# A change to a kernel

A Trainium2 kernel in raw Bass. Each change is traced through the code before it is run; then its result is given, and at the end why.

## The inputs

From the reference program:

~~~python
kernel_name = 'mk_seq_postln_d1_jaxref_r8_20844c'
_drawn_inputs = setup_inputs
def setup_inputs(seed: int=0):
    np.random.seed(seed)
    _w = jnp.asarray
    def _L0_attn_setup():
        import jax, jax.numpy as jnp
        import numpy as np
        HEADS = 16
        SEGS = 8
        def _rotate_half(x):
            x1, x2 = jnp.split(x, 2, axis=-1)
            return jnp.concatenate([-x2, x1], axis=-1)
        def _split_heads(t, h):
            b, n, dim = t.shape
            d = dim // h
            return t.reshape(b, n, h, d).transpose(0, 2, 1, 3).reshape(b * h, n, d)
        def _merge_heads(t, b, h):
            c, n, d = t.shape
            return t.reshape(b, h, n, d).transpose(0, 2, 1, 3).reshape(b, n, h * d)
        key = jax.random.key(seed)
        ks = jax.random.split(key, 5)
        b, n, dim = (2, 512, 128)
        x = jax.random.normal(ks[0], (b, n, dim), dtype=jnp.float32)
        w = lambda k: jax.random.normal(k, (dim, dim), dtype=jnp.float32) * 0.02
        return {'x': x, 'Wq': w(ks[1]), 'Wkv': w(ks[2]), 'Wo': w(ks[3]), 'bo': jnp.zeros((dim,), jnp.float32), 'Wo0': w(ks[4]), 'bo0': jnp.zeros((dim,), jnp.float32)}
    _L0_attn_in = _L0_attn_setup()
    def _L0_ffn_setup():
        import jax, jax.numpy as jnp
        import numpy as np
        B, S, H, F, E = (4, 256, 128, 512, 8)
        key = jax.random.key(seed)
        ks = jax.random.split(key, 8)
        s = 1.0 / np.sqrt(H)
        sf = 1.0 / np.sqrt(F)
        return {'x': jax.random.normal(ks[0], (B, S, H), jnp.float32), 'wr': jax.random.uniform(ks[1], (H, E), jnp.float32, -s, s), 'br': jax.random.uniform(ks[2], (E,), jnp.float32, -s, s), 'w1': jax.random.uniform(ks[3], (E, H, F), jnp.float32, -s, s), 'b1': jax.random.uniform(ks[4], (E, F), jnp.float32, -s, s), 'w2': jax.random.uniform(ks[5], (E, F, H), jnp.float32, -sf, sf), 'b2': jax.random.uniform(ks[6], (E, H), jnp.float32, -sf, sf)}
    _L0_ffn_in = _L0_ffn_setup()
    _d = {'L0_attn_x': _L0_attn_in['x'], 'L0_attn_Wq': _L0_attn_in['Wq'], 'L0_attn_Wkv': _L0_attn_in['Wkv'], 'L0_attn_Wo': _L0_attn_in['Wo'], 'L0_attn_bo': _L0_attn_in['bo'], 'L0_attn_Wo0': _L0_attn_in['Wo0'], 'L0_attn_bo0': _L0_attn_in['bo0'], 'L0_ffn_wr': _L0_ffn_in['wr'], 'L0_ffn_br': _L0_ffn_in['br'], 'L0_ffn_w1': _L0_ffn_in['w1'], 'L0_ffn_b1': _L0_ffn_in['b1'], 'L0_ffn_w2': _L0_ffn_in['w2'], 'L0_ffn_b2': _L0_ffn_in['b2']}
    _x0 = _d['L0_attn_x']
    _d['L0_attn_x'] = jax.random.normal(jax.random.fold_in(jax.random.key(seed), 1), (32, 256, 128), dtype=_x0.dtype)
    del _x0
    return _d
def setup_inputs(seed=0):
    import zlib
    import numpy as np
    out = dict(_drawn_inputs(seed))
    spreads = {'L0_attn_bo': (0.0, 0.1), 'L0_attn_bo0': (0.0, 0.1)}
    factors = {'L0_attn_Wq': 8.0,
     'L0_attn_Wkv': 2.697,
     'L0_attn_Wo': 2.929,
     'L0_attn_Wo0': 5.347,
     'L0_ffn_b1': 3.136}
    for name, (base, spread) in spreads.items():
        noise = np.random.default_rng([zlib.crc32(name.encode()), seed]).standard_normal(out[name].shape)
        drawn = base * np.exp(spread * noise) if base else spread * noise
        out[name] = jnp.asarray(drawn.astype(out[name].dtype))
    for name, factor in factors.items():
        out[name] = (out[name] * factor).astype(out[name].dtype)
    return out
~~~

## The kernel

This version passes the check below. Parts that the changes do not touch are left out, as marked.

~~~python
from contextlib import ExitStack
import numpy as np
import concourse.bass as bass
from concourse import mybir
F32 = mybir.dt.float32
BF16 = mybir.dt.bfloat16
I32 = mybir.dt.int32
ACT = mybir.ActivationFunctionType
ALU = mybir.AluOpType
AX = mybir.AxisListType
P = 128
BATCHES, SEQ, DIM = 32, 256, 128
HEADS, HD = 16, 8
SEG = 32
WIN = 2 * SEG
UNITS = BATCHES * SEQ // P
TOKENS = BATCHES * SEQ
EXPERTS, FF = 8, 512
CH = FF // P
ROW = DIM + 4
REGION = TOKENS + P
TILES = 72
RING = 8
MASKED = -1e30
EPS = 1e-5
SCALE = float(HD) ** -0.5
CF = {}
CB = {}
def _layout(table, widths):
    at = 0
    for name, w in widths:
# ... lines 32 to 38 stand in the diff
    f = np.zeros((P, NF), np.float32)
    b = np.zeros((P, NB), np.float32)
    def put(a, table, name, v):
        lo, hi = table[name]
        a[:, lo:hi] = np.broadcast_to(v, (P, hi - lo))
    p = np.arange(P)
    put(f, CF, "ident", np.eye(P))
    inv_freq = (np.float32(1.0) / np.float32(10000.0) ** (np.arange(0, HD, 2, dtype=np.float32) / np.float32(HD)))
    angle = np.arange(SEQ, dtype=np.float32)[:, None] * inv_freq.astype(np.float32)[None, :]
    angle = np.concatenate([angle, angle], axis=-1).astype(np.float32)
# ... lines 49 to 54 stand in the diff
    heads = np.zeros((P, 2, P), np.float32)
    for n in range(32):
        pair, h = n // HEADS, n % HEADS
        heads[n, pair, h * HD:(h + 1) * HD] = 1.0
    put(f, CF, "heads", heads.reshape(P, -1))
    put(f, CF, "tok", p[:, None] + P * np.arange(4)[None])
    put(f, CF, "rev", 8.0 - np.arange(8)[None])
    put(f, CF, "first", REGION * np.arange(8)[None])
    put(f, CF, "part", p[:, None])
    put(f, CF, "half", -0.5)
    put(f, CF, "upto", 128.0 * np.arange(64)[None])
    e = np.arange(8)
    put(f, CF, "before", (e[None, :] <= e[:, None]).reshape(1, 64))
    put(f, CF, "tile", np.arange(TILES)[None])
    put(b, CB, "ident", np.eye(P))
    mask = np.zeros((P, 2, HEADS, SEG), np.float32)
    block, query = p // SEG % 2, p % SEG
    key = np.arange(SEG)
    causal = (block[:, None] == 1) & (key[None, :] > query[:, None])
    mask += np.where(causal, MASKED, 0.0)[:, None, None, :]
    mask[:SEG, 0] = MASKED
    put(b, CB, "mask", mask.reshape(P, -1))
    pick = np.zeros((4, 32, 2, HEADS, SEG), np.float32)
    for pair in range(2):
        for h in range(HEADS):
            pick[:3, pair * HEADS + h, pair, h] = 1.0
    put(b, CB, "pick", pick.reshape(P, -1))
    put(b, CB, "below", p[:, None] < p[None, :])
    put(b, CB, "ones", 1.0)
    return f, b.astype(mybir.dt.np(BF16))
def layer(nc, x, wq, wkv, wo, bo, wo0, bo0, wr, br, w1, b1, w2, b2, cf, cb, out):
    ctx = ExitStack()
    with ctx:
# ... lines 88 to 91 left out
        def sem(name):
            return ctx.enter_context(nc.semaphore(name))
        routed = nc.dram_tensor("routed_rows", [EXPERTS * REGION + P, ROW], F32).ap()
        x_rows = x.rearrange("b (c p) d -> b p c d", p=P)
        out_rows = out.rearrange("b n d -> (b n) d")
        cf_sb, cb_sb = sb("cf_sb", [P, NF]), sb("cb_sb", [P, NB], BF16)
        wq_sb, wkv_sb, wo_sb, wo0_sb = (sb(n, [P, P]) for n in ("wq_sb", "wkv_sb", "wo_sb", "wo0_sb"))
# ... lines 99 to 101 left out
        w1_sb = sb("w1_sb", [P, EXPERTS * FF])
        w2_sb = sb("w2_sb", [P, EXPERTS * CH * P])
        bias_in = sb("bias_in", [EXPERTS, FF + P])
        bias_rest = sb("bias_rest", [EXPERTS, 2, FF + P])
        bias_part = sb("bias_part", [EXPERTS, 3, FF + P], BF16)
        bias3 = sb("bias3", [3, EXPERTS, FF + P], BF16)
        def cfs(name, rows=P):
            lo, hi = CF[name]
            return cf_sb[0:rows, lo:hi]
        def cbs(name, rows=P):
            lo, hi = CB[name]
            return cb_sb[0:rows, lo:hi]
        ident, ident_b = cfs("ident"), cbs("ident")
# ... lines 115 to 118 left out
        xT = sb("xT", [P, 2, SEQ])
        k_cos, k_sin, q_cos, q_sin = (sb(n, [P, SEQ]) for n in ("k_cos", "k_sin", "q_cos", "q_sin"))
        qT = sb("qT", [P, 2, SEQ])
        kv_win = sb("kv_win", [P, 2, 8, 2, SEG])
        k_own = sb("k_own", [P, 2, HEADS, SEQ])
        V_STEP = 4 * P + 2 * HD
# ... lines 125 to 151 left out
        pad = sb("pad", [P, ROW])
        pad_at, pad_i = sb("pad_at", [P, 8]), sb("pad_i", [P, 8], I32)
# ... lines 154 to 172 left out
        weights_in, experts_in, biases_in, bias_parts_in = sem("weights_in"), sem("experts_in"), sem("biases_in"), sem("bias_parts_in")
        x_loaded = [sem(f"x_loaded{i}") for i in range(2)]
        setup_dve, setup_pool = sem("setup_dve"), sem("setup_pool")
        xT_made, xT_ready = sem("xT_made"), sem("xT_ready")
        k_made, k_turned, k_ready = sem("k_made"), sem("k_turned"), sem("k_ready")
        k_own_ready = [sem(f"k_own_ready{i}") for i in range(2)]
        q_made, q_turned, q_ready = sem("q_made"), sem("q_turned"), sem("q_ready")
        v_made, v_ready = sem("v_made"), sem("v_ready")
        x_bias_ready = sem("x_bias_ready")
        k_own_zero, rot_made, projection_read = (sem(n) for n in ("k_own_zero", "rot_made", "projection_read"))
        scores_made, max_ready, max_turned = sem("scores_made"), sem("max_ready"), sem("max_turned")
        neg_ready, part1_ready, part2_ready, max_parts_ready = (
            sem(n) for n in ("neg_ready", "part1_ready", "part2_ready", "max_parts_ready"))
        shifted, prob_ready, prob_t_ready = sem("shifted"), sem("prob_ready"), sem("prob_t_ready")
        tree_step, key_sum_ready, total_made, inverse_ready, inverse_wide, inverse_copied = (
            sem(n) for n in ("tree_step", "key_sum_ready", "total_made", "inverse_ready", "inverse_wide", "inverse_copied"))
        values_made, headed_ready = sem("values_made"), sem("headed_ready")
        attn_made, resid_ready, stats_ready, mv_ready, veps_ready, inv_ready, rstd_ready = (
            sem(n) for n in ("attn_made", "resid_ready", "stats_ready", "mv_ready", "veps_ready", "inv_ready", "rstd_ready"))
        row_ready, x1T_made, x1T_ready, route_made = sem("row_ready"), sem("x1T_made"), sem("x1T_ready"), sem("route_made")
        score_ready, top_ready, at_top_ready, keyed_ready, ktop_ready, chosen_ready = (
            sem(n) for n in ("score_ready", "top_ready", "at_top_ready", "keyed_ready", "ktop_ready", "chosen_ready"))
        rank_made, place8_ready, place_prod_ready, place_ready, place_i_ready, base_ready = (
            sem(n) for n in ("rank_made", "place8_ready", "place_prod_ready", "place_ready", "place_i_ready", "base_ready"))
        token_set = sem("token_set")
        row_out = [sem(f"row_out{i}") for i in range(4)]
        table_step, table_ready, pad_at_ready, pads_out = sem("table_step"), sem("table_ready"), sem("pad_at_ready"), sem("pads_out")
        rows_loaded = [sem(f"rows_loaded{i}") for i in range(RING)]
        rowsT_made, rowsT_ready, hid_made, hid_ready, hidT_made, hidT_ready, y_made = (
            sem(n) for n in ("rowsT_made", "rowsT_ready", "hid_made", "hid_ready", "hidT_made", "hidT_ready", "y_made"))
        sum2_ready, stats2_ready, mv2_ready, veps2_ready, rstd2_ready, done_ready, token_ready = (
            sem(n) for n in ("sum2_ready", "stats2_ready", "mv2_ready", "veps2_ready", "rstd2_ready", "done_ready", "token_ready"))
        tile_out = [sem(f"tile_out{i}") for i in range(RING)]
        WEIGHTS = 16 * 11
        def held(eng, count):
            return count if isinstance(count, int) else eng.compute_val(count)
        def settled(eng):
            eng.wait_ge(setup_pool, 1)
        def unit_loop(eng, slot):
            for k in range(12):
                slot(k, k // 4 * 2, k, k, k % 4)
            with eng.Fori(0, (UNITS - 16) // 8) as r:
                for half in range(2):
                    k0, b0 = eng.snap(r * 8 + (12 + 4 * half)), eng.snap(r * 4 + (6 + 2 * half))
                    for j in range(4):
                        slot(k0 + j, b0, 12, UNITS - 5, j)
            for j in range(4):
                k = UNITS - 4 + j
                slot(k, UNITS // 2 - 2, k, k, j)
# ... lines 222 to 233 left out
        def _(sp):
            sp.dma_start(cf_sb[:, :], cf).then_inc(weights_in, 16)
            sp.dma_start(x_in[:, 0], x_rows[0]).then_inc(x_loaded[0], 16)
            sp.dma_start(wq_sb[:, :], wq).then_inc(weights_in, 16)
            sp.dma_start(wkv_sb[:, :], wkv).then_inc(weights_in, 16)
            sp.dma_start(x_in[:, 1], x_rows[1]).then_inc(x_loaded[1], 16)
            sp.dma_start(cb_sb[:, :], cb).then_inc(weights_in, 16)
            sp.dma_start(wo_sb[:, :], wo).then_inc(weights_in, 16)
            sp.dma_start(wo0_sb[:, :], wo0).then_inc(weights_in, 16)
            sp.dma_start(wr_sb[:, :], wr).then_inc(weights_in, 16)
            sp.dma_start(br_sb[:, :], br.partition_broadcast(P)).then_inc(weights_in, 16)
            sp.dma_start(bo_sb[:, 1], bo.partition_broadcast(P)).then_inc(weights_in, 16)
            sp.dma_start(bo_sb[SEG:P, 0], bo.partition_broadcast(P - SEG)).then_inc(weights_in, 16)
            sp.dma_start(bo_sb[0:SEG, 0], bo0.partition_broadcast(SEG)).then_inc(weights_in, 16)
            sp.dma_start(bias_in[:, 0:FF], b1).then_inc(biases_in, 16)
            sp.dma_start(bias_in[:, FF:], b2).then_inc(biases_in, 16)
# ... lines 250 to 259 stand in the diff
                sp.dma_start(x_in[:, par], x_rows[bass.ds(batch, 1)].rearrange("b p c d -> (b p) c d")
                             if not isinstance(batch, int) else x_rows[batch]).then_inc(x_loaded[par], 16)
            def spread_k(batch, par):
                sp.wait_ge(k_ready, batch + 1)
                for h in range(HEADS):
# ... lines 265 to 277 stand in the diff
            sp.wait_ge(pads_out, 16 * (EXPERTS + 1))
            def slot(t, r, lo, hi, j):
                if lo >= RING:
                    sp.wait_ge(sum2_ready, t - (RING - 1))
                    sp.wait_ge(token_ready, t - (RING - 1))
                at = sp.value_load(tile_row_i[0:1, bass.ds(t, 1)], min_val=0, max_val=EXPERTS * REGION)
                sp.dma_start(rows_in[:, j], routed[bass.ds(at, P), :]).then_inc(rows_loaded[j], 16)
            tile_loop(sp, slot)
            for i in range(RING):
                sp.wait_ge(tile_out[i], 16 * (TILES // RING))
        @block.tensor
        def _(pe):
            def turn_x(batch, par):
                pe.wait_ge(x_loaded[par], (batch // 2 + 1) * 16 if isinstance(batch, int) else batch * 8 + (8 if par else 16))
                for c in range(2):
                    mm = pe.transpose(B6[:, c * P:(c + 1) * P], x_in[:, par, c], ident)
                mm.then_inc(xT_made, 1)
            def project(batch, par, w, made):
                pe.wait_ge(xT_ready, batch + 1)
                pe.matmul(B6[:, 0:SEQ], w[:, :], xT[:, par], start=True, stop=True).then_inc(made, 1)
            def turn_v(batch, par):
                pe.wait_ge(k_ready, batch + 1)
                for pair in range(4):
                    mm = pe.transpose(B6[:, pair * P:(pair + 1) * P],
                                      kv_win[:, par, 2 * pair:2 * pair + 2].rearrange("p s b k -> p (s b k)"), ident)
                mm.then_inc(v_made, 1)
            def masks(c):
                for pair in range(2):
                    pe.matmul(S[:, 2 * c + pair], ident_b, mask[:, min(c + pair, 1)], start=True, stop=False, skip_group_check=True)
            def scores(c, par, pair):
                for s2 in range(2):
                    for blk in range(2):
# ... lines 310 to 313 left out
                        mm = pe.matmul(S[quad:quad + 32, 2 * c + pair], qT[:, par, SEG * s:SEG * s + SEG],
                                       k_own[:, par, :, SEG * (s - 1 + blk):SEG * (s + blk)],
# ... lines 316 to 319 left out
                for pair in range(2):
                    mm = pe.matmul(S[:, 2 * c + pair], max_part[:, ring], pick[:, pair], start=False, stop=True,
                                   skip_group_check=True)
                mm.then_inc(shifted, 1)
            def slot(k, b, lo, hi, j):
                c, par = j % 2, j // 2
                nv, nx, nq = b + j // 2 + 1, b + j // 2 + 2, b + (j + 3) // 2
                prep_v = j % 2 == 0 and hi // 2 + 1 < BATCHES
                prep_x = j % 2 == 0 and hi // 2 + 2 < BATCHES
                prep_q = j % 2 == 1 and (hi + 3) // 2 < BATCHES
                pe.wait_ge(max_parts_ready, k + 1)
                shift(c, c)
                if lo >= 1:
                    if lo >= 5 and j % 2:
                        pe.wait_ge(base_ready, b + (j - 1) // 2 - 1)
                    spread_inverse(k - 1)
                if prep_v and lo >= 4:
# ... lines 337 to 342 stand in the diff
                        settled(pe)
                        pe.wait_ge(q_ready, batches)
                        pe.wait_ge(k_own_ready[(j + 1) // 2 % 2], spread)
                    scores((c + 1) % 2, (j + 1) // 2 % 2, 0)
                if lo >= 4 and j % 2 == 0:
                    pe.wait_ge(inverse_copied, k)
                    route(b + j // 2 - 2)
                if prep_x:
                    pe.wait_ge(v_ready, nv + 1)
# ... lines 352 to 359 stand in the diff
                    project(nx, j // 2 % 2, wkv_sb, k_made)
                if hi + 2 < UNITS:
                    pe.wait_ge(prob_ready, k + 1)
                    masks(c)
                if hi + 1 < UNITS:
                    if prep_x or prep_q:
                        pe.wait_ge(projection_read, k + 5)
                    elif prep_v:
                        pe.wait_ge(v_ready, nv + 1)
                    if lo >= 3 and j % 2:
                        turn_rows_of_pair(b + (j + 1) // 2 - 2, (j + 1) % 4)
                    turn_maxima(k + 1, (c + 1) % 2)
                values(k, b, lo, j)
                if lo >= 1:
                    pe.wait_ge(resid_ready, k)
# ... lines 375 to 380 stand in the diff
            def turn_rows_of_pair(m, ring):
                pe.wait_ge(row_ready, 2 * m + 2)
                for i in range(2):
                    mm = pe.transpose(B6[:, P * (i + 1):P * (i + 2)], row[:, ring + i, 0:P], ident)
                mm.then_inc(x1T_made, 1)
            def route(m):
                pe.wait_ge(x1T_ready, m + 1)
                for i in range(2):
                    mm = pe.matmul(B7[:, P + 8 * i:P + 8 * i + 8], x1T[:, i], wr_sb[:, :], start=True, stop=True)
                mm.then_inc(route_made, 1)
            def totals(u):
                pe.wait_ge(key_sum_ready, u + 1)
                pe.matmul(B7[0:32, P:P + WIN], key_sum[:, :], cfs("pairs"), start=True, stop=True).then_inc(total_made, 1)
            def spread_inverse(u):
                pe.wait_ge(inverse_ready, u + 1)
                for pair in range(2):
                    mm = pe.matmul(B7[:, 64 * pair:64 * pair + 64], cfs("heads", 32)[:, pair * P:(pair + 1) * P], inverse[:, :],
                                   start=True, stop=True)
                mm.then_inc(inverse_wide, 1)
            def values(k, b, lo, j):
# ... lines 401 to 408 left out
                for s2 in range(2):
                    rows = slice(64 * s2, 64 * s2 + 64)
                    for pair in range(2):
                        for a in range(2):
                            for g in range(4):
                                v_at = (V_STEP - 2 * HD) * a + P * (2 * c + pair) + 32 * g
# ... lines 415 to 419 left out
            def output(u, c, scored):
# ... lines 421 to 426 left out
                if c == 0:
                    for h in range(2):
                        mm = pe.matmul(B7[0:SEG, 0:P], headed[:, c, h, 0:SEG], wo0_own[:, h], start=(h == 0), stop=(h == 1))
# ... lines 430 to 438 left out
            pe.wait_ge(setup_dve, 1)
            turn_x(0, 0)
            project(0, 0, wkv_sb, k_made)
# ... lines 442 to 444 left out
            project(0, 0, wq_sb, q_made)
            masks(0)
            masks(1)
# ... lines 448 to 450 left out
            project(1, 1, wkv_sb, k_made)
            pe.wait_ge(k_own_ready[0], 16 * HEADS)
# ... lines 453 to 456 left out
            project(1, 1, wq_sb, q_made)
# ... lines 458 to 460 left out
            last = UNITS - 1
            pe.wait_ge(base_ready, UNITS // 2 - 2)
            spread_inverse(last)
            pe.wait_ge(inverse_copied, UNITS)
            output(last, 1, None)
            for m in (UNITS // 2 - 2, UNITS // 2 - 1):
                turn_rows_of_pair(m, m % 2 * 2)
                if m == UNITS // 2 - 2:
                    pe.wait_ge(resid_ready, UNITS)
# ... lines 470 to 474 left out
            def turn_rows(t, r, tlo, j):
# ... lines 476 to 478 left out
                pe.transpose(B6[:, 0:P], rows_in[:, j, 0:P], ident).then_inc(rowsT_made, 1)
            def first_product(t, tlo, j):
                e = pe.value_load(tile_e_i[0:1, bass.ds(t, 1)], min_val=0, max_val=EXPERTS - 1)
# ... lines 482 to 484 left out
                pe.matmul(S[:, j % 2], ones3, b13[:, bass.ds(e * (FF + P), FF)], start=True, stop=False)
                pe.matmul(S[:, j % 2], rowsT[:, j % 2], w1_sb[:, bass.ds(e * FF, FF)], start=False, stop=True).then_inc(hid_made, 1)
            def turn_hidden(t, tlo, j):
# ... lines 488 to 490 left out
                for c in range(CH):
                    mm = pe.transpose(S[:, 2 + j % 2, c * P:(c + 1) * P], hid[:, j % 2, c * P:(c + 1) * P], ident)
                mm.then_inc(hidT_made, 1)
            def second_product(t, tlo, j):
                e = pe.value_load(tile_e_i[0:1, bass.ds(t, 1)], min_val=0, max_val=EXPERTS - 1)
# ... lines 496 to 498 left out
                pe.matmul(O[:, j % 2, 0:P], ones3, b13[:, bass.ds(e * (FF + P) + FF, P)], start=True, stop=False)
                for c in range(CH):
                    mm = pe.matmul(O[:, j % 2, 0:P], hidT[:, j % 2, c * P:(c + 1) * P],
                                   w2_sb[:, bass.ds(e * (CH * P) + c * P, P)], start=False, stop=(c == CH - 1))
                mm.then_inc(y_made, 1)
            b13 = bias3[:, :, :].rearrange("a e n -> a (e n)")
            pe.wait_ge(table_ready, 1)
            pe.wait_ge(bias_parts_in, 48)
            pe.wait_ge(experts_in, 32)
            turn_rows(0, 0, 0, 0)
            pe.wait_ge(rowsT_ready, 1)
            turn_rows(1, 0, 1, 1)
            first_product(0, 0, 0)
            def tile_slot(t, r, lo, hi, j):
                if hi + 2 < TILES:
                    turn_rows(t + 2, r + (j + 2) // RING, lo + 2, (j + 2) % RING)
                if hi + 1 < TILES:
                    first_product(t + 1, lo + 1, (j + 1) % RING)
                if lo >= 1:
                    second_product(t - 1, lo - 1, (j - 1) % RING)
                turn_hidden(t, lo, j)
            tile_loop(pe, tile_slot)
# ... lines 521 to 543 stand in the diff
                    dve.wait_ge(free, batch)
                dve.tensor_tensor(by_sin[:, :], B6[:, 0:SEQ], cfs("sin"), ALU.mult).then_inc(rot_made, 1)
                dve.tensor_tensor(by_cos[:, :], B6[:, 0:SEQ], cfs("cos"), ALU.mult).then_inc(projection_read, 1)
            def swap_halves(by_sin, turned, turns):
                turns = held(dve, turns)
                settled(dve)
                dve.wait_ge(rot_made, turns)
                dve.stream_shuffle(by_sin[:, :], by_sin[:, :], [i ^ (HD // 2) for i in range(32)]).then_inc(turned, 1)
            def row_maximum(u, c):
                dve.wait_ge(scores_made, u + 1)
                dve.tensor_reduce(row_max[:, c], S[:, 2 * c:2 * c + 2].rearrange("p a (g k) -> p (a g) k", k=SEG),
                                  AX.X, ALU.max).then_inc(max_ready, 1)
            def max_parts(k, c):
                dst = max_part[:, c].rearrange("m (s b i) -> m s b i", s=2, b=2)
                def by_segment(a):
                    return a[:, :].rearrange("m (s i) -> m s i", s=2)
                def wide(a):
                    return by_segment(a).unsqueeze(2).to_broadcast([32, 2, 2, SEG])
                dve.wait_ge(max_turned, k + 1)
                dve.tensor_reduce(by_segment(neg_max), B6[0:32, 0:P].rearrange("m (s b i) -> m s i b", s=2, b=2),
                                  AX.X, ALU.max, negate=True).then_inc(neg_ready, 1)
                if not isinstance(k, int) or k >= 2:
                    deviation(k - 2, c)
                dve.wait_ge(neg_ready, k + 1)
                dve.tensor_copy(dst[0:32], wide(neg_max)).then_inc(part1_ready, 1)
                dve.wait_ge(part1_ready, k + 1)
                dve.tensor_tensor(by_segment(rest1), by_segment(neg_max), dst[0:32, :, 0], ALU.subtract)
                dve.tensor_tensor(by_segment(part2), by_segment(neg_max), dst[0:32, :, 0], ALU.subtract).then_inc(part2_ready, 1)
                dve.tensor_tensor(dst[32:64], wide(neg_max), dst[0:32], ALU.subtract)
                dve.wait_ge(part2_ready, k + 1)
                dve.tensor_tensor(dst[64:96], wide(rest1), wide(part2), ALU.subtract).then_inc(max_parts_ready, 1)
            def invert(u):
                dve.wait_ge(total_made, u + 1)
                dve.reciprocal(inverse[:, :], B7[0:32, P:P + WIN]).then_inc(inverse_ready, 1)
            def divide(u, c):
                dve.wait_ge(inverse_copied, u + 1)
                dve.wait_ge(values_made, u + 1)
                dve.tensor_tensor(headed[:, c].rearrange("p h (r s i) -> p s (h r) i", r=2, s=2),
                                  O[:, :, 0:P].rearrange("p s (q i) -> p s q i", i=SEG),
                                  inverse_sb[:, :, :].rearrange("p h (r s i) -> p s (h r) i", r=2, s=2),
                                  ALU.mult).then_inc(headed_ready, 1)
# ... lines 585 to 598 left out
            def key_experts(m):
                dve.wait_ge(at_top_ready, m + 1)
                dve.tensor_tensor(keyed[:, :, :], at_top[:, :, :], both(cfs("rev")), ALU.mult).then_inc(keyed_ready, 1)
# ... lines 602 to 604 left out
            def one_hot(m):
                dve.wait_ge(ktop_ready, m + 1)
                dve.tensor_tensor(chosen[:, :, :], both(cfs("rev")), all8(ktop), ALU.is_equal).then_inc(chosen_ready, 1)
# ... lines 608 to 627 left out
            def pick_places(m):
                dve.wait_ge(place8_ready, m + 1)
                dve.tensor_tensor(place_prod[:, :, :], place8[:, :, :], chosen[:, :, :], ALU.mult).then_inc(place_prod_ready, 1)
# ... lines 631 to 642 left out
            def slot(k, b, lo, hi, j):
                c = j % 2
                o = (c + 1) % 2
                nv, nx, nq = b + j // 2 + 1, b + j // 2 + 2, b + (j + 3) // 2
                prep_v = j % 2 == 0 and hi // 2 + 1 < BATCHES
                prep_x = j % 2 == 0 and hi // 2 + 2 < BATCHES
                prep_q = j % 2 == 1 and (hi + 3) // 2 < BATCHES
# ... lines 650 to 667 left out
                if hi + 1 < UNITS:
# ... lines 669 to 671 left out
                if prep_x:
                    turn(nx, k_made, k_ready, k_cos, k_sin, 2)
                if prep_q:
                    turn(nq, q_made, q_ready, q_cos, q_sin, 2)
                if m is not None:
                    find_top(m)
                if lo >= 1:
                    add_residual.batch = b + (j - 1) // 2
                    add_residual(k - 1, o, (j - 1) % 4)
                if m is not None:
                    key_experts(m)
                if prep_x:
                    swap_halves(k_sin, k_turned, k + 5)
                if prep_q:
                    swap_halves(q_sin, q_turned, k + 5)
                if m is not None:
                    top_key(m)
                if lo >= 1:
                    deviation_parts(k - 1, o)
                if m is not None:
                    one_hot(m)
            turn(0, k_made, k_ready, k_cos, k_sin, 0)
# ... lines 694 to 699 stand in the diff
            turn(1, q_made, q_ready, q_cos, q_sin, 1)
            swap_halves(q_sin, q_turned, 4)
            unit_loop(dve, slot)
            last = UNITS - 1
            def choose_and_place(m):
                for step in (add_score, top_score, find_top, key_experts, top_key, one_hot):
                    step(m)
                add_places(m, m % 2)
                pick_places(m)
                sum_places(m)
                positions.sent = 16 * (m // 2)
                positions(m, m % 2 * 2)
            deviation(last - 1, 0)
            invert(last)
            divide(last, 1)
            add_residual.batch = BATCHES - 1
# ... lines 716 to 721 stand in the diff
            fill = base[:, 1]
            dve.tensor_scalar(pad_at[:, :], fill, cfs("part"), None, ALU.add).then_inc(table_step, 1)
            dve.tensor_tensor(count8[:, :], fill[0:1], cfs("first", 1), ALU.subtract).then_inc(table_step, 1)
            dve.wait_ge(table_step, 2)
            dve.tensor_copy(pad_i[:, :], pad_at[:, :]).then_inc(pad_at_ready, 1)
            dve.tensor_tensor(over[:, :, :], count8[:, :].unsqueeze(2).to_broadcast([1, 8, 64]),
                              cfs("upto", 1).unsqueeze(1).to_broadcast([1, 8, 64]), ALU.is_gt).then_inc(table_step, 1)
            dve.wait_ge(table_step, 3)
            dve.tensor_reduce(tiles8[:, :], over[:, :, :], AX.X, ALU.add).then_inc(table_step, 1)
            dve.wait_ge(table_step, 4)
            dve.tensor_tensor(cum_prod[:, :, :], tiles8[:, :].unsqueeze(1).to_broadcast([1, 8, 8]),
                              cfs("before", 1).rearrange("p (a b) -> p a b", a=8), ALU.mult).then_inc(table_step, 1)
            dve.tensor_scalar(jump8[:, :], tiles8[:, :], -float(P), float(REGION), ALU.mult, ALU.add).then_inc(table_step, 1)
            dve.wait_ge(table_step, 6)
            dve.tensor_reduce(cum8[:, :], cum_prod[:, :, :], AX.X, ALU.add).then_inc(table_step, 1)
            dve.wait_ge(table_step, 7)
            dve.tensor_tensor(past[:, :, :], cfs("tile", 1).unsqueeze(2).to_broadcast([1, TILES, 8]),
                              cum8[:, :].unsqueeze(1).to_broadcast([1, TILES, 8]), ALU.is_ge).then_inc(table_step, 1)
            dve.wait_ge(table_step, 8)
            dve.tensor_tensor(past_jump[:, :, :], past[:, :, :], jump8[:, :].unsqueeze(1).to_broadcast([1, TILES, 8]),
                              ALU.mult).then_inc(table_step, 1)
# ... lines 743 to 745 left out
            dve.tensor_scalar(tile_e_i[:, :], tile_e[:, :], float(EXPERTS - 1), None, ALU.min).then_inc(table_step, 1)
            dve.wait_ge(table_step, 12)
            dve.scalar_tensor_tensor(out=tile_row[:, :], in0=cfs("tile", 1), scalar=float(P), in1=tile_j[:, :],
                                     op0=ALU.mult, op1=ALU.add).then_inc(table_step, 1)
            dve.wait_ge(table_step, 13)
            dve.tensor_scalar(tile_row_i[:, :], tile_row[:, :], float(EXPERTS * REGION), None, ALU.min).then_inc(table_ready, 1)
# ... lines 752 to 765 left out
            def normalise2(t, j):
                dve.wait_ge(rstd2_ready, t + 1)
                dve.tensor_scalar(done_rows[:, j], sum2[:, j % 2], mv2[:, j % 2, 0:1], rstd2[:, j % 2],
                                  ALU.subtract, ALU.mult).then_inc(done_ready, 1)
            def tile_slot(t, r, lo, hi, j):
# ... lines 771 to 780 left out
        def _(act):
            def copy_xT(batch, par):
                act.wait_ge(xT_made, batch + 1)
                act.copy(xT[:, par], B6[:, 0:SEQ]).then_inc(xT_ready, 1)
            def copy_v(batch, par):
                act.wait_ge(v_made, batch + 1)
                act.copy(v_own[:, par].rearrange("p (a x) -> p a x", a=2)[:, :, 0:4 * P]
                         .rearrange("p a (q r) -> p a q r", r=32)[:, :, :, 0:2 * HD],
                         B6[:, :].rearrange("p (q a d) -> p a q d", a=2, d=2 * HD)).then_inc(v_ready, 1)
# ... lines 790 to 793 left out
            def copy_x1T(m, read):
                act.wait_ge(x1T_made, m + 1)
                if read is not None:
                    act.wait_ge(neg_ready, read)
# ... lines 798 to 806 left out
            def slot(k, b, lo, hi, j):
                c = j % 2
                nv, nx, nq = b + j // 2 + 1, b + j // 2 + 2, b + (j + 3) // 2
                prep_v = j % 2 == 0 and hi // 2 + 1 < BATCHES
                prep_x = j % 2 == 0 and hi // 2 + 2 < BATCHES
                prep_q = j % 2 == 1 and (hi + 3) // 2 < BATCHES
# ... lines 813 to 828 left out
            copy_inverse(UNITS - 1)
            normalise(UNITS - 2, 0, 2, 16 * ((UNITS - 2) // 4))
            copy_x1T(UNITS // 2 - 2, None)
            normalise(UNITS - 1, 1, 3, 16 * ((UNITS - 1) // 4))
            copy_x1T(UNITS // 2 - 1, None)
# ... lines 834 to 842 left out
            def tile_slot(t, r, lo, hi, j):
                if hi + 2 < TILES:
                    copy_rows(t + 2, j)
                if hi + 1 < TILES:
# ... lines 847 to 849 left out
        def _(pool):
            nc.gpsimd.memset(kv_win[:, :, 0, 0], 0.0).then_inc(setup_pool, 1)
            nc.gpsimd.memset(v_own[:, :, :], 0.0).then_inc(setup_pool, 1)
            nc.gpsimd.memset(row[:, :, :], 0.0).then_inc(setup_pool, 1)
            nc.gpsimd.memset(pad[:, :], 0.0).then_inc(setup_pool, 1)
            pool.wait_ge(weights_in, WEIGHTS)
            pool.wait_ge(setup_pool, 4)
            for i in range(4):
                nc.gpsimd.tensor_copy(row[:, i, DIM:DIM + 1], cfs("tok")[:, i:i + 1]).then_inc(token_set, 1)
            nc.gpsimd.tensor_scalar(pad[:, DIM:DIM + 1], cfs("part"), 1.0, float(TOKENS), ALU.mult, ALU.add).then_inc(setup_pool, 1)
            pool.wait_ge(setup_pool, 5)
            pool.dma_start(routed[EXPERTS * REGION:EXPERTS * REGION + P, :], pad[:, :]).then_inc(pads_out, 16)
            def add_k(batch, par):
                pool.wait_ge(k_turned, batch + 1)
                by_seg = [a[:, :].rearrange("p (s k) -> p s k", k=SEG) for a in (k_cos, k_sin)]
                nc.gpsimd.tensor_tensor(kv_win[:, par, :, 1], by_seg[0], by_seg[1], ALU.add)
                nc.gpsimd.tensor_tensor(kv_win[:, par, 1:, 0], by_seg[0][:, 0:7], by_seg[1][:, 0:7], ALU.add).then_inc(k_ready, 1)
# ... lines 867 to 874 left out
            def sum_keys(u, c):
                src = prob[:, c].rearrange("p (g k) -> p g k", k=SEG)
                steps = [src, tree[:, :, :], tree2[:, :, :], tree3[:, :, :], tree4[:, :, :]]
                pool.wait_ge(prob_ready, u + 1)
                for n in range(4):
                    w = SEG >> (n + 1)
# ... lines 881 to 883 left out
            def inverse_deviation(u, c):
# ... lines 885 to 887 left out
                nc.gpsimd.tensor_scalar(mean_neg[:, c], mean_var[:, c, 0:1], -1.0, 0.0, ALU.mult, ALU.add)
                nc.gpsimd.tensor_scalar(veps[:, :], mean_var[:, c, 1:2], 1.0, EPS, ALU.mult, ALU.add).then_inc(veps_ready, 1)
                pool.wait_ge(veps_ready, units)
                nc.gpsimd.tensor_tensor(rstd[:, c], veps[:, :], cfs("half"), ALU.pow).then_inc(inv_ready, 1)
                pool.wait_ge(inv_ready, units)
                nc.gpsimd.tensor_tensor(mean_part[:, c], mean_neg[:, c], rstd[:, c], ALU.mult).then_inc(rstd_ready, 1)
            def send(u, m, ring, ulo):
                if ulo >= 4:
# ... lines 896 to 898 left out
                    nc.gpsimd.tensor_scalar(row[:, ring, DIM:DIM + 1], row[:, ring, DIM:DIM + 1], 1.0, 4.0 * P,
                                            ALU.mult, ALU.add).then_inc(token_set, 1)
                units, pairs = held(pool, u + 1), held(pool, m + 1)
                settled(pool)
                pool.wait_ge(token_set, units if ulo >= 4 else 4)
                pool.wait_ge(place_i_ready, pairs)
                pool.wait_ge(row_ready, units)
                nc.gpsimd.indirect_dma_start(out=routed, out_offset=bass.IndirectOffsetOnAxis(ap=place_i[:, ring:ring + 1], axis=0),
                                             in_=row[:, ring], in_offset=None).then_inc(row_out[ring], 16)
            def slot(k, b, lo, hi, j):
                c = j % 2
                nv, nx, nq = b + j // 2 + 1, b + j // 2 + 2, b + (j + 3) // 2
                prep_v = j % 2 == 0 and hi // 2 + 1 < BATCHES
                prep_x = j % 2 == 0 and hi // 2 + 2 < BATCHES
                prep_q = j % 2 == 1 and (hi + 3) // 2 < BATCHES
                if j % 2 and hi + 1 < UNITS:
# ... lines 915 to 919 left out
                if prep_x:
                    add_k(nx, j // 2 % 2)
                if prep_q:
                    add_q(nq, (j + 3) // 2 % 2)
                if lo >= 5:
                    send.sent = (16 * ((k - 5) // 4) if isinstance(k, int) else b * 8 - (32 if j < 1 else 16))
                    send(k - 5, b + (j - 5) // 2, (j - 5) % 4, k - 5 if isinstance(k, int) else 4)
            add_k(0, 0)
            add_q(0, 0)
            add_bias(0, 0, 0)
            add_k(1, 1)
            add_q(1, 1)
            unit_loop(pool, slot)
            last = UNITS - 1
            inverse_deviation(last, 1)
            for u in range(last - 4, UNITS):
# ... lines 936 to 942 stand in the diff
                tiles = held(pool, t + 1)
                settled(pool)
                pool.wait_ge(mv2_ready, tiles)
                nc.gpsimd.tensor_scalar(veps2[:, :], mv2[:, j % 2, 1:2], 1.0, EPS, ALU.mult, ALU.add).then_inc(veps2_ready, 1)
                pool.wait_ge(veps2_ready, tiles)
                nc.gpsimd.tensor_tensor(rstd2[:, j % 2], veps2[:, :], cfs("half"), ALU.pow).then_inc(rstd2_ready, 1)
            def write_out(t, j):
                tiles = held(pool, t + 1)
                settled(pool)
                pool.wait_ge(done_ready, tiles)
                pool.wait_ge(token_ready, tiles)
                nc.gpsimd.indirect_dma_start(out=out_rows, out_offset=bass.IndirectOffsetOnAxis(ap=token_i[:, j:j + 1], axis=0),
                                             in_=done_rows[:, j], in_offset=None, bounds_check=TOKENS - 1,
                                             oob_is_err=False).then_inc(tile_out[j], 16)
            def tile_slot(t, r, lo, hi, j):
                if lo >= 1:
# ... lines 959 to 967 left out
def kernel(**inputs):
# ... lines 969 to 972 left out
    for name in _INS:
        arrays[f"in_{name}"] = np.ascontiguousarray(inputs[name])
# ... lines 975 to 977 left out
    args.append(nc.dram_tensor("out", (BATCHES, SEQ, DIM), F32, kind="ExternalOutput").ap())
# ... lines 979 to 981 left out
~~~

## The check

Each version is built for the chip and then run in the instruction-level simulator with its race detector on. The run must end, and the outputs must be finite and agree with the reference within bounds. A version can fail by a data race, a semaphore race, a deadlock, NaN or inf, wrong values, a read of memory that it has not written, or a refusal by the build. The simulator fills memory that was never written with NaN and refuses most reads of bytes that still belong to an earlier tile. The race detector takes semaphore waits and drains, with what follows from them, as order. Queue order serves between TensorE's matmuls and transposes, except in the row-tile case below; on another engine it does not order a compute instruction's write after an earlier compute instruction's read, whatever the distance. It also counts as data races, when nothing orders them, two engines on one PSUM bank and 32-partition quadrant, reads included; two matmuls from different row tiles of one tiling mode into one bank and quadrant; and two Pool instructions in which different Q7 cores both read or both write the same 16 partitions, the cores being counted from each operand's start partition. A wait on an engine's compute instruction covers its earlier compute instructions. Most reads of SBUF or PSUM bytes last written under another tensor's name are refused, padding included.

## Change 1, to the kernel above

~~~diff
--- before.py
+++ after.py
@@ -32,7 +32,7 @@
         table[name] = (at, at + w)
         at += w
     return at
-NF = _layout(CF, [("ident", P), ("cos", SEQ), ("sin", SEQ), ("own2", 2), ("pairs", WIN), ("heads", 2 * P), ("tok", 4),
+NF = _layout(CF, [("ident", P), ("cos", SEQ), ("sin", SEQ), ("own2", 2), ("own16", HEADS), ("pairs", WIN), ("heads", 2 * P), ("tok", 4),
                   ("rev", 8), ("first", 8), ("part", 1), ("half", 1), ("upto", 64), ("before", 64), ("tile", TILES)])
 NB = _layout(CB, [("ident", P), ("mask", 2 * 512), ("pick", 2 * 512), ("below", P), ("ones", P)])
 def constants():
@@ -49,6 +49,7 @@
     d = p % HD
     put(f, CF, "cos", np.cos(angle)[:, d].T)
     put(f, CF, "sin", (np.sin(angle)[:, d] * np.where(d < HD // 2, 1.0, -1.0)[None, :]).T)
+    put(f, CF, "own16", (p[:, None] // HD == np.arange(HEADS)[None]))
     put(f, CF, "own2", (p[:, None] // HD % 2 == np.arange(2)[None]))
     c = np.arange(WIN)
     put(f, CF, "pairs", (p[:, None] // 64 == c[None] // 32) & (p[:, None] % 32 == c[None] % 32))
@@ -250,10 +251,6 @@
             sp.dma_start(w1_sb[:, :].rearrange("p (e f) -> p e f", e=EXPERTS), w1.rearrange("e h f -> h e f")).then_inc(experts_in, 16)
             sp.dma_start(w2_sb[:, :].rearrange("p (e c n) -> p e c n", e=EXPERTS, c=CH),
                          w2.rearrange("e (c p) n -> p e c n", p=P)).then_inc(experts_in, 16)
-            sp.wait_ge(setup_dve, 7)
-            for part in range(3):
-                sp.dma_start(bias3[part:part + 1].rearrange("a e n -> a (e n)"),
-                             bias_part[:, part, :]).then_inc(bias_parts_in, 16)
             def load(batch, par):
                 sp.wait_ge(x_bias_ready, batch - 1)
                 sp.wait_ge(xT_made, batch - 1)
@@ -265,13 +262,21 @@
                     rows = slice(HD * h, HD * h + HD)
                     sp.dma_start(k_own[rows, par, h].rearrange("p (s k) -> p s k", k=SEG), kv_win[rows, par, :, 1]).then_inc(k_own_ready[par], 16)
             sp.wait_ge(k_own_zero, 1)
-            spread_k(0, 0)
             with sp.Fori(1, BATCHES // 2) as r:
                 b0 = sp.snap(r * 2)
                 for par in range(2):
                     load(b0 + par, par)
                     spread_k(b0 + (par - 1), 1 - par)
             spread_k(BATCHES - 1, 1)
+            sp.wait_ge(setup_dve, 7)
+            for part in range(3):
+                sp.dma_start(bias3[part:part + 1].rearrange("a e n -> a (e n)"),
+                             bias_part[:, part, :]).then_inc(bias_parts_in, 16)
+            sp.wait_ge(setup_pool, 6)
+            sp.wait_ge(pad_at_ready, 1)
+            for e in range(EXPERTS // 2, EXPERTS):
+                at = sp.value_load(pad_i[0:1, e:e + 1], min_val=0, max_val=EXPERTS * REGION)
+                sp.dma_start(routed[bass.ds(at, P), :], pad[:, :]).then_inc(pads_out, 16)
             sp.wait_ge(table_ready, 1)
             for i in range(4):
                 sp.wait_ge(row_out[i], 16 * (UNITS // 4))
@@ -337,6 +342,9 @@
                     pe.wait_ge(x1T_ready, b + j // 2 - 1)
                 if prep_v:
                     turn_v(nv, (j // 2 + 1) % 2)
+                if prep_q:
+                    pe.wait_ge(neg_ready, k + 1)
+                    project(nq, (j + 3) // 2 % 2, wq_sb, q_made)
                 if hi + 1 < UNITS:
                     if j % 2 == 1:
                         batches, spread = held(pe, b + (j + 1) // 2 + 1), held(pe, b * (8 * HEADS) + ((j + 1) // 4 + 1) * (16 * HEADS))
@@ -352,8 +360,6 @@
                     turn_x(nx, j // 2 % 2)
                 if hi + 1 < UNITS:
                     scores((c + 1) % 2, (j + 1) // 2 % 2, 1)
-                if prep_q:
-                    project(nq, (j + 3) // 2 % 2, wq_sb, q_made)
                 if lo >= 1:
                     output(k - 1, (c + 1) % 2, b + j // 2 - 1 if lo >= 4 and j % 2 == 0 else None)
                 if prep_x:
@@ -375,6 +381,8 @@
                 if lo >= 4 and j % 2 == 0:
                     rank(b + j // 2 - 2)
                 totals(k)
+                if hi + 2 < UNITS:
+                    masks(c)
             def turn_maxima(u, c):
                 pe.wait_ge(max_ready, u + 1)
                 pe.transpose(B6[0:32, 0:P], row_max[:, c], ident).then_inc(max_turned, 1)
@@ -521,23 +529,13 @@
             second_product(TILES - 1, TILES - 1, RING - 1)
         @block.vector
         def _(dve):
-            dve.memset(k_own[:, :, :, :].rearrange("p a h n -> p (a h n)"), 0.0).then_inc(k_own_zero, 1)
+            dve.memset(k_own[:, 1].rearrange("p h n -> p (h n)"), 0.0).then_inc(k_own_zero, 1)
             dve.wait_ge(weights_in, WEIGHTS)
             for h in range(2):
                 dve.tensor_scalar(wo_own[:, h], wo_sb[:, :], cfs("own2")[:, h:h + 1], None, ALU.mult)
                 dve.tensor_scalar(wo0_own[:, h], wo0_sb[:, :], cfs("own2")[:, h:h + 1], None, ALU.mult)
             dve.tensor_copy(base[:, 1], cfs("first")).then_inc(setup_dve, 1)
             dve.memset(max_part[:, :, :], 0.0).then_inc(setup_dve, 1)
-            dve.wait_ge(biases_in, 32)
-            dve.tensor_copy(bias_part[:, 0], bias_in[:, :]).then_inc(setup_dve, 1)
-            dve.wait_ge(setup_dve, 3)
-            dve.tensor_tensor(bias_rest[:, 0], bias_in[:, :], bias_part[:, 0], ALU.subtract).then_inc(setup_dve, 1)
-            dve.wait_ge(setup_dve, 4)
-            dve.tensor_copy(bias_part[:, 1], bias_rest[:, 0]).then_inc(setup_dve, 1)
-            dve.wait_ge(setup_dve, 5)
-            dve.tensor_tensor(bias_rest[:, 1], bias_rest[:, 0], bias_part[:, 1], ALU.subtract).then_inc(setup_dve, 1)
-            dve.wait_ge(setup_dve, 6)
-            dve.tensor_copy(bias_part[:, 2], bias_rest[:, 1]).then_inc(setup_dve, 1)
             def turn(batch, made, free, by_cos, by_sin, blo):
                 dve.wait_ge(made, batch + 1)
                 if blo >= 1:
@@ -694,6 +692,11 @@
             swap_halves(k_sin, k_turned, 1)
             turn(0, q_made, q_ready, q_cos, q_sin, 0)
             swap_halves(q_sin, q_turned, 2)
+            dve.wait_ge(k_ready, 1)
+            for h in range(HEADS):
+                ins = dve.tensor_scalar(k_own[:, 0, h].rearrange("p (s k) -> p s k", k=SEG), kv_win[:, 0, :, 1],
+                                        cfs("own16")[:, h:h + 1], None, ALU.mult)
+            ins.then_inc(k_own_ready[0], 16 * HEADS)
             turn(1, k_made, k_ready, k_cos, k_sin, 1)
             swap_halves(k_sin, k_turned, 3)
             row_maximum(0, 0)
@@ -716,6 +719,16 @@
             add_residual(last, 1, 3)
             deviation_parts(last, 1)
             deviation(last, 1)
+            dve.wait_ge(biases_in, 32)
+            dve.tensor_copy(bias_part[:, 0], bias_in[:, :]).then_inc(setup_dve, 1)
+            dve.wait_ge(setup_dve, 3)
+            dve.tensor_tensor(bias_rest[:, 0], bias_in[:, :], bias_part[:, 0], ALU.subtract).then_inc(setup_dve, 1)
+            dve.wait_ge(setup_dve, 4)
+            dve.tensor_copy(bias_part[:, 1], bias_rest[:, 0]).then_inc(setup_dve, 1)
+            dve.wait_ge(setup_dve, 5)
+            dve.tensor_tensor(bias_rest[:, 1], bias_rest[:, 0], bias_part[:, 1], ALU.subtract).then_inc(setup_dve, 1)
+            dve.wait_ge(setup_dve, 6)
+            dve.tensor_copy(bias_part[:, 2], bias_rest[:, 1]).then_inc(setup_dve, 1)
             choose_and_place(UNITS // 2 - 2)
             choose_and_place(UNITS // 2 - 1)
             dve.wait_ge(base_ready, UNITS // 2)
@@ -936,7 +949,7 @@
                 send.sent = 16 * (u // 4)
                 send(u, u // 2, u % 4, u)
             pool.wait_ge(pad_at_ready, 1)
-            for e in range(EXPERTS):
+            for e in range(EXPERTS // 2):
                 nc.gpsimd.indirect_dma_start(out=routed, out_offset=bass.IndirectOffsetOnAxis(ap=pad_i[:, e:e + 1], axis=0),
                                              in_=pad[:, :], in_offset=None).then_inc(pads_out, 16)
             def inverse_deviation2(t, j):
~~~

### Trace

1. Hunks in order.
   - Layout: `own16`, 16 fp32 columns in `cf_sb`.
   - Constants: the `own16` fill.
   - SP: the `bias3` DMAs leave the prologue.
   - SP: `spread_k(0, 0)` goes. After the batch loop come the `bias3` DMAs, `wait_ge(setup_pool, 6)`, `wait_ge(pad_at_ready, 1)` and four pad DMAs for experts 4 to 7 on `pads_out`.
   - PE: the q `project` into B6 moves ahead of the scores, behind `neg_ready`.
   - PE: a second `masks(c)` into S banks 2c and 2c+1 follows `totals(k)`.
   - DVE: the memset covers `k_own[:, 1]` only; the bias split leaves the prologue.
   - DVE: 16 `tensor_scalar` instructions write `k_own[:, 0]`, and the last adds 256 to `k_own_ready[0]`.
   - DVE: the bias split returns after `deviation(last, 1)`.
   - Pool: the pad loop runs over four experts.

2. `own16`: `p[:, None] // HD == np.arange(HEADS)` is [128, 16] and matches its width. It arrives with `cf`, which `dve.wait_ge(weights_in, WEIGHTS)` covers before any DVE reader. Growth is 64 bytes per partition.

3. `k_own[:, 0]` no longer has a memset. Does any byte stay NaN? For h = 0 to 15 the out view is [128, 8, 32], 256 columns on all 128 partitions, so all 16 × 256 are written. Partitions outside head h receive a finite key times 0. The source `kv_win[:, 0, :, 1]` is written by Pool `add_k(0, 0)`, whose second instruction adds 1 to `k_ready`; `dve.wait_ge(k_ready, 1)` covers both. That Pool instruction needs only `k_turned` 1, which the earlier `swap_halves(k_sin, k_turned, 1)` gives, so DVE is not waiting on itself.

4. Does the count on `k_own_ready[0]` still fit? PE's prologue waits for `16 * HEADS` = 256, and DVE adds 256 at once. Slot 3 (b = 0, j = 3) waits for 0 + 2·256 = 512: the DVE 256 plus batch 2's sixteen DMAs. Those DMAs start after `k_ready` 3, which follows `k_made` 3 from `project(2, ...)` in slot 0. PE reaches that after its wait for 256 and after batch 0's scores. The two sources therefore cannot mix below 256, and the batch 2 overwrite follows both the DVE writes and the PE reads. The Trainium skill's DMA page advises a dedicated semaphore at 0 at first DMA use, which this mix departs from; whether the builder objects is not shown.

5. SP without `spread_k(0, 0)`: at r = 1 it does load(2), spread(1), load(3), spread(2); at r = 15 load(30), spread(29), load(31), spread(30); then `spread_k(31, 1)`. load(2) keeps `x_bias_ready` 1 and `xT_made` 1. The removed call's own `k_ready` wait guarded only its own DMAs. The order holds.

6. The moved q projection writes B6 columns 0 to 255. What still reads B6 then? In slot 1 PE has passed `max_parts_ready` 2, and `neg_ready` 2 covers the DVE read of the turned maxima. The even slot 0 ended its V copy with `v_ready`, its x copy with `xT_ready`, and its k projection with `projection_read`. An x1T pair from slot 3 is released by `x1T_ready` before slot 4's `turn_v`, ahead of slot 5's projection. The middle loop repeats this. The last q projection is k = 59, since (59+3)//2 = 31, and slot 58 still has `prep_v`. xT of batch 31 was waited for when slot 58 projected k. Nothing overlaps.

7. The second `masks(c)`: S banks 2c and 2c+1 were freed by `prob_ready` k+1 before the first `masks(c)`, whose guarded block remains. Between the two, the printed score calls target the other pair of banks. Both use `start=True` with equal operands; the Trainium skill's PSUM page says such a matmul clears the bits and overwrites, so the mask is not doubled. Scores for k+2 enter in slot k+1.

8. Bias split: `setup_dve` is 2 after `base` and `max_part`; the moved lines bring 3, 4, 5, 6, 7, each dependent step behind its own wait. SP's wait for 7 comes after its batch loop, and DVE arrives there after the units without needing SP's later work. PE still waits `bias_parts_in` 48 = 3·16 before `first_product`. No cycle here.

9. Pads: Pool sends the spare region (16) and experts 0 to 3 (64), SP experts 4 to 7 (64): 144 = `16 * (EXPERTS + 1)`. `pad_at_ready` precedes the `value_load` of `pad_i`.

10. Does `setup_pool` ever reach 6? The increments, from the top of the Pool body: memset `kv_win` 1, memset `v_own` 2, memset `row` 3, memset `pad` 4, then the `tensor_scalar` on `pad[:, DIM:DIM + 1]` 5. The four `tensor_copy` instructions go to `token_set`. Pool's own `pool.wait_ge(setup_pool, 5)` stands directly behind the fifth, before the DMA that reads `pad`. From `def _(pool)` to `add_k` every line is printed, and there is no sixth.

11. Could a sixth come elsewhere? `settled` only waits for 1, and no printed ACT, PE, DVE or SP line increments `setup_pool`. The diff adds only the wait. Omitted stretches on Pool before `tile_slot` lie inside functions called per unit, batch or tile, no place for a one-time setup increment. On the printed lines the value stops at 5.

12. Consequence: SP finishes `spread_k(31, 1)` and the three bias DMAs, then stays at 6. The four SP pad DMAs never issue, `pads_out` stops at 80, and `rows_in` is never loaded. PE's tile phase waits for rows that do not come, and DVE, ACT and Pool wait behind it.

13. Weighing: the `k_own` rewrite, early projection, duplicate masks and bias move close by the lines quoted. The wait for 6 against five increments is met on every schedule, before any output row is written. The forecast is a hang on SP; the remaining doubt is an unseen sixth increment.

Verdict before the run: it deadlocks (chance of passing: 10 in 100).

### Result

The version deadlocked.

~~~text
DeadlockException: Deadlock detected!
simulate(): machine quiescent with 25 timeline(s) still parked — deadlock:
  core 0 I-153: parked on SemWait { wait: SyncWait { sync_type: semaphore, id: 107, ant_name: Some("setup_pool"), wait_mode: sem_ge_imm, wait_value: Some(6), wait_reg: None }, receive_overhead_ns: 0 }
  core 0 I-2823: parked on SemWait { wait: SyncWait { sync_type: semaphore, id: 174, ant_name: Some("rows_loaded0"), wait_mode: sem_ge_imm, wait_value: Some(16), wait_reg: None }, receive_overhead_ns: 29 }
  core 0 I-6745: parked on SemWait { wait: SyncWait { sync_type: semaphore, id: 186, ant_name: Some("hidT_made"), wait_mode: sem_ge_imm, wait_value: Some(1), wait_reg: None }, receive_overhead_ns: 7 }
  core 0 I-7489: parked on SemWait { wait: SyncWait { sync_type: semaphore, id: 182, ant_name: Some("rowsT_made"), wait_mode: sem_ge_imm, wait_value: Some(1), wait_reg: None }, receive_overhead_ns: 8 }
[cut]
~~~

## Trying a fix

Steps 10 to 12 found it: instruction I-153 is SP's `sp.wait_ge(setup_pool, 6)`, parked on a semaphore with five increments. The waits on `rows_loaded0`, `hidT_made` and `rowsT_made` follow from it. The fifth increment completes `pad`, which is all that SP's pad DMAs need.

~~~diff
--- before.py
+++ after.py
@@ -273,5 +273,5 @@
                 sp.dma_start(bias3[part:part + 1].rearrange("a e n -> a (e n)"),
                              bias_part[:, part, :]).then_inc(bias_parts_in, 16)
-            sp.wait_ge(setup_pool, 6)
+            sp.wait_ge(setup_pool, 5)
             sp.wait_ge(pad_at_ready, 1)
             for e in range(EXPERTS // 2, EXPERTS):
~~~

Count 5 covers both writes of `pad`, and `pad_at_ready` covers `pad_i`, so SP can issue four pad DMAs and bring `pads_out` to 144. The new risk is what the hang hid: dynamic direct writes into `routed` beside Pool's indirect ones, and the tile phase itself. The pad rows start after each expert's tokens and lie in separate regions, so they should not overlap. A pass is likely. Chance of passing: 88 in 100.

The patched version stopped with an error in the simulator.

~~~text
RuntimeError: Attempt to update semaphore #173 pads_out but it's being used by a software dma
~~~

### A second try, on top of the first

The first cause was right and its fault is gone: SP passes `setup_pool` 5. The fault that it hid now shows. The message names semaphore 173, `pads_out`, as in use by a software DMA when something else updates it. Pool's direct DMA of the spare region and its four indirect ones add 5·16 = 80; the change made SP's four direct DMAs add 64 to the same semaphore. SP's come from the hardware generator, and the simulator refuses that mix. The moved pads need a semaphore that only SP's DMAs raise, and SP must wait for both: 16 + 64 = 80 on `pads_out` and 64 on the new one. Returning the pads to Pool would undo the split. `k_own_ready[0]` mixes DVE with SP's DMAs, with no software DMA, and the first run got past it.

~~~diff
--- before.py
+++ after.py
@@ -199,4 +199,5 @@
         row_out = [sem(f"row_out{i}") for i in range(4)]
         table_step, table_ready, pad_at_ready, pads_out = sem("table_step"), sem("table_ready"), sem("pad_at_ready"), sem("pads_out")
+        sp_pads_out = sem("sp_pads_out")
         rows_loaded = [sem(f"rows_loaded{i}") for i in range(RING)]
         rowsT_made, rowsT_ready, hid_made, hid_ready, hidT_made, hidT_ready, y_made = (
@@ -277,9 +278,10 @@
             for e in range(EXPERTS // 2, EXPERTS):
                 at = sp.value_load(pad_i[0:1, e:e + 1], min_val=0, max_val=EXPERTS * REGION)
-                sp.dma_start(routed[bass.ds(at, P), :], pad[:, :]).then_inc(pads_out, 16)
+                sp.dma_start(routed[bass.ds(at, P), :], pad[:, :]).then_inc(sp_pads_out, 16)
             sp.wait_ge(table_ready, 1)
             for i in range(4):
                 sp.wait_ge(row_out[i], 16 * (UNITS // 4))
-            sp.wait_ge(pads_out, 16 * (EXPERTS + 1))
+            sp.wait_ge(pads_out, 16 * (EXPERTS // 2 + 1))
+            sp.wait_ge(sp_pads_out, 16 * (EXPERTS - EXPERTS // 2))
             def slot(t, r, lo, hi, j):
                 if lo >= RING:
~~~

Each semaphore now has one kind of DMA behind it, and the counts 80 and 64 cover all nine pad transfers before the first load of `rows_in`. One more semaphore is needed; the printed ids, up to 186, leave room below 256. What remains open is the unseen tile phase and a possible overlap report on `routed`, where the written rows are disjoint by region and count. A pass is likely. Chance of passing: 88 in 100.

The patched version passed the check.

The pass confirms both counts, 80 and 64, and that nothing else fails in the simulator; on a chip the patched version was not run. The two patches together cure both faults, keep the pad split and use one more semaphore. No other printed place needs it. The first forecast said that SP's four DMAs would "bring `pads_out` to 144"; false, as the simulator refused such an update. `k_own_ready[0]` stays mixed and passed.

## Why change 1 failed

Two rules decide the case. The first comes from the code: a wait above the sum of all increments of its semaphore cannot end. The Trainium skill's hang page names unsatisfiable semaphore waits as a usual cause, so a chip would hang too (not run). The second comes from the simulator's refusal: a semaphore that a software DMA raises may not also be raised by SP's DMAs. What a chip does with that sharing was not run.

Before the change all nine pad transfers were issued by Pool, after its own wait for the true count, 5, so SP needed no wait on `setup_pool` for them, and `pads_out` had software DMAs alone behind it.

The trace in hindsight. Step 10 decided it, and steps 11 and 12 carried it to the stall. The result settles step 11's doubt about an unseen sixth increment.

Step 9 missed the second fault: its total of 144 is right, 16 + 64 = 80 from Pool and 64 from SP, but it did not ask whether Pool's software DMAs and SP's DMAs may raise one semaphore. The run of the first try answered no. Step 13 left that item out of its weighing. The hang stood in front of it, so the verdict is untouched.

Step 7 misplaces the score calls: none is printed between the two `masks(c)`, since both stand above the first; its conclusion does not need them. Step 4's mixed `k_own_ready[0]` stays in the patched version and passed, which settles that builder doubt. Steps 6 and 7 leaned partly on omitted code, since the lines that raise `x1T_ready` and `prob_ready` are not printed; step 11 leaned on omitted Pool stretches.

To carry over. When work moves to another engine behind a new wait on a setup semaphore, count every increment of that semaphore and compare the sum with the awaited value. When the moved work is a DMA, also ask who else raises its completion semaphore: Pool's software DMAs and SP's DMAs may not share one.
